# A change to a kernel

A Trainium2 kernel in Tile. Each change is traced through the code before it is run; then its result is given, and at the end why.

## The inputs

From the reference program:

~~~python
kernel_name = 'mk_cond_resid_d1_seqx_r4_d36b50'
def setup_inputs(seed: int=0):
    np.random.seed(seed)
    _w = jnp.asarray
    def _rec_inputs():
        import jax
        import jax.numpy as jnp
        _rk = jax.random.key(seed)
        x = -0.0005207 + 1.001 * jax.random.normal(jax.random.fold_in(_rk, 1), (8, 512, 256), jnp.float32)
        _lenS = 512 - jax.random.randint(jax.random.fold_in(_rk, 7), (8,), 0, max(1, 512 // 4) + 1, jnp.int32)
        _lenS2 = 512 - jax.random.randint(jax.random.fold_in(_rk, 8), (8,), 0, max(1, 512 // 4) + 1, jnp.int32)
        fside_Bx8_0 = jax.random.uniform(jax.random.fold_in(_rk, 11), (8, 8), jnp.float32, 0.0, 0.556406)
        condB_sharedgateprob = jax.random.uniform(jax.random.fold_in(_rk, 12), (8,), jnp.float32, 0.0, 0.794948)
        return (x, fside_Bx8_0, condB_sharedgateprob)
    x, fside_Bx8_0, condB_sharedgateprob = _rec_inputs()
    def _L0_cond_setup():
        import jax, jax.numpy as jnp
        import numpy as np
        E, B, S, D, F = (8, 2, 256, 256, 1024)
        key = jax.random.key(seed)
        ks = jax.random.split(key, 9)
        sc_d = 1.0 / np.sqrt(D)
        sc_f = 1.0 / np.sqrt(F)
        hidden_states = jax.random.normal(ks[0], (B, S, D), dtype=jnp.float32)
        gating_probs = jax.nn.softmax(jax.random.normal(ks[1], (B, E), dtype=jnp.float32), axis=-1)
        shared_gate_prob = jax.nn.sigmoid(jax.random.normal(ks[2], (B, 1), dtype=jnp.float32))
        Wg = jax.random.normal(ks[3], (E, D, F), dtype=jnp.float32) * sc_d
        Wu = jax.random.normal(ks[4], (E, D, F), dtype=jnp.float32) * sc_d
        Wd = jax.random.normal(ks[5], (E, F, D), dtype=jnp.float32) * sc_f
        Sg = jax.random.normal(ks[6], (D, F), dtype=jnp.float32) * sc_d
        Su = jax.random.normal(ks[7], (D, F), dtype=jnp.float32) * sc_d
        Sd = jax.random.normal(ks[8], (F, D), dtype=jnp.float32) * sc_f
        return {'hidden_states': hidden_states, 'gating_probs': gating_probs, 'shared_gate_prob': shared_gate_prob, 'Wg': Wg, 'Wu': Wu, 'Wd': Wd, 'Sg': Sg, 'Su': Su, 'Sd': Sd}
    _L0_cond_all = _L0_cond_setup()
    _L0_cond_in = {k: v for k, v in _L0_cond_all.items() if k in ('Wg', 'Wu', 'Wd', 'Sg', 'Su', 'Sd')}
    del _L0_cond_all
    return {'x': x, 'fside_Bx8_0': fside_Bx8_0, 'condB_sharedgateprob': condB_sharedgateprob, 'L0_cond_Wg': _L0_cond_in['Wg'], 'L0_cond_Wu': _L0_cond_in['Wu'], 'L0_cond_Wd': _L0_cond_in['Wd'], 'L0_cond_Sg': _L0_cond_in['Sg'], 'L0_cond_Su': _L0_cond_in['Su'], 'L0_cond_Sd': _L0_cond_in['Sd']}
~~~

## The kernel

This version passes the check below.

~~~python
from contextlib import ExitStack
import concourse.bass as bass
import concourse.tile as tile
from concourse import mybir
from concourse.bass import ts
from concourse.masks import make_identity
from concourse._compat import with_exitstack
F32 = mybir.dt.float32
AF = mybir.ActivationFunctionType
ALU = mybir.AluOpType
PSUM = bass.MemoryType.PSUM
@with_exitstack
def kernel_body(
    ctx: ExitStack,
    tc: tile.TileContext,
    x: bass.AP,
    gates: bass.AP,
    shared_gate: bass.AP,
    Wg: bass.AP,
    Wu: bass.AP,
    Wd: bass.AP,
    Sg: bass.AP,
    Su: bass.AP,
    Sd: bass.AP,
    out: bass.AP,
):
    nc = tc.nc
    B, S, D = x.shape
    E, _, F = Wg.shape
    P = 128
    HS = S // 2
    NT = S // P
    NE = E + 1
    NR = 4
    NH = B // NR
    C8 = (0.0, 0.5, -0.5, 1.0, -1.0, 2.0, -2.0, 4.0)
    CD = (0.0, 1.0, -1.0, 2.0)
    const = ctx.enter_context(tc.tile_pool(name="const", bufs=1))
    wpool = ctx.enter_context(tc.tile_pool(name="w", bufs=5))
    upool = ctx.enter_context(tc.tile_pool(name="u", bufs=4))
    fpool = ctx.enter_context(tc.tile_pool(name="wf", bufs=4))
    xpool = ctx.enter_context(tc.tile_pool(name="x4", bufs=4))
    vpool = ctx.enter_context(tc.tile_pool(name="v", bufs=3))
    pdpool = ctx.enter_context(tc.tile_pool(name="pd", bufs=4))
    hpool = ctx.enter_context(tc.tile_pool(name="h", bufs=5))
    sumpool = ctx.enter_context(tc.tile_pool(name="sum", bufs=9))
    tpool = ctx.enter_context(tc.tile_pool(name="t", bufs=1))
    apool = ctx.enter_context(tc.tile_pool(name="ap", bufs=1))
    vspool = ctx.enter_context(tc.tile_pool(name="vs", bufs=5))
    spool = ctx.enter_context(tc.tile_pool(name="s", bufs=3))
    dpool = ctx.enter_context(tc.tile_pool(name="d", bufs=5))
    udpool = ctx.enter_context(tc.tile_pool(name="ud", bufs=2))
    iopool = ctx.enter_context(tc.tile_pool(name="io", bufs=2))
    dram = ctx.enter_context(
        tc.tile_pool(name="dram", bufs=1, space=bass.MemoryType.DRAM)
    )
    ps_g = ctx.enter_context(tc.tile_pool(name="ps_g", bufs=3, space=PSUM))
    ps_o = ctx.enter_context(tc.tile_pool(name="ps_o", bufs=1, space=PSUM))
    ps_s = ctx.enter_context(tc.tile_pool(name="ps_s", bufs=1, space=PSUM))
    ident = const.tile([P, P], F32, name="ident")
    make_identity(nc, ident)
    gp = nc.gpsimd
    ve = nc.vector
    paced = [False]
    def behind_in_order(ins, name):
        tc.add_manual_dep(
            ins.ins, name,
            mybir.DependencyInfo(
                mybir.DependencyClass.NoSync, mybir.DependencyReason.DATA
            ),
        )
    def transfer(to, at):
        ins = nc.sync.dma_start(to, at)
        if paced[0]:
            traced = reversed(nc.cur_bb.bb.instructions)
            product = next(i for i in traced if i.engine == mybir.EngineType.PE)
            behind_in_order(ins, product.name)
    def mm(to, w, b, start):
        nc.tensor.matmul(to, w, b, start=start, stop=True, skip_group_check=True)
    def weights(e):
        return (Wg[e], Wu[e], Wd[e]) if e < E else (Sg, Su, Sd)
    coef = const.tile([P, NE, B], F32, name="coef")
    gt = const.tile([P, B, E], F32, name="gt")
    sgt = const.tile([P, B], F32, name="sgt")
    def load_gates():
        nc.scalar.dma_start(
            gt.rearrange("p b e -> p (b e)"),
            gates.rearrange("b e -> (b e)").partition_broadcast(P),
        )
        nc.scalar.dma_start(sgt, shared_gate.partition_broadcast(P))
    def make_coef():
        rest = const.tile([P, B], F32, name="rest")
        gp.tensor_scalar(rest, sgt, -1.0, 1.0, ALU.mult, ALU.add)
        for e in range(E):
            gp.tensor_tensor(coef[:, e, :], gt[:, :, e], rest, ALU.mult)
        gp.tensor_copy(coef[:, E, :], sgt)
    def new_po(name):
        return ps_o.tile([P, S], F32, tag="po", name=name)
    def new_stage(name):
        return ps_s.tile([P, S], F32, tag="st", name=name)
    def new_g(m, name):
        return ps_g.tile([P, S], F32, tag=f"g{m}", name=name)
    def touch_banks():
        banks = [
            pool.tile([P, S], F32, tag=tag, name=f"touch{tag}{k}")
            for pool, tag, n in (
                (ps_g, "g0", 3), (ps_g, "g1", 3), (ps_o, "po", 1), (ps_s, "st", 1)
            )
            for k in range(n)
        ]
        zero = spool.tile([P, 2 * S], mybir.dt.bfloat16, tag="sg", name="zero")[:, :S]
        ve.memset(zero, 0.0)
        warm = const.tile([P, 1], F32, name="warm")
        nc.scalar.activation(warm, ident[:, 0:1], AF.Silu)
        for bank in banks:
            nc.tensor.matmul(bank, zero[:, 0:P], zero, start=True, stop=True)
    hub_dram, form_dram = {}, {}
    hub = {}
    def dram_tile(name, shape):
        return dram.tile(shape, F32, tag=name, name=name)
    def first_rows(rows):
        for b in range(NR):
            pool = xpool if b < 2 else iopool
            xv = hub[b] = pool.tile(
                [P, 2, S], F32, tag="x4" if b < 2 else "io", name=f"xv{b}_0"
            )
            for k in (1, 0):
                pt = (new_po if k else new_stage)(f"ptx{b}_{k}")
                at = pt.rearrange("d (l t h) -> d t h l", l=4, h=32)
                for t in range(NT):
                    nc.tensor.transpose(at[:, t], rows[b][:, t, ts(k, P)], ident)
                if k == 1:
                    nc.scalar.copy(xv[:, 1], pt)
                    continue
                for s in range(2):
                    c = C8[2 * b + s]
                    if c == 0.0:
                        ve.tensor_copy(xv[:, 0, ts(s, HS)], pt[:, ts(s, HS)])
                    else:
                        ve.scalar_tensor_tensor(
                            xv[:, 0, ts(s, HS)], xv[:, 1, ts(s, HS)], -c,
                            pt[:, ts(s, HS)], ALU.mult, ALU.add,
                        )
            to = hub_dram[0, b] = dram_tile(f"xd0_{b}", [P, 2, S])
            transfer(to, xv)
            yield
    class Unit:
        pass
    units = []
    for h in range(NH):
        for e in range(NE):
            u = Unit()
            u.n, u.h, u.e = len(units), h, e
            u.opens, u.closes = e == 0, e == NE - 1
            u.name = f"{h}_{e}"
            u.WR, u.WD, u.Pt, u.Dt, u.rows, u.cols, u.HB, u.X = ({} for _ in range(8))
            u.UD, u.V, u.S = {}, {}, {}
            units.append(u)
    def half(t, s):
        return t[:, ts(s, HS)]
    def load_weights(u, b):
        t = u.WR[b] = wpool.tile([P, 2, 2, 2, P], F32, tag="w", name=f"w{u.name}_{b}")
        for m in range(2):
            transfer(
                t[:, m].rearrange("p k j f -> p k (j f)"),
                weights(u.e)[m][:, ts(b, 2 * P)].rearrange("(k p) f -> p k f", p=P),
            )
    def make_at(u, b):
        t = u.WR[b]
        first = 1 if C8[2 * b] == 0.0 else 0
        st = new_stage(f"at{u.name}_{b}").rearrange("p (m j f) -> p m j f", m=2, j=2)
        for j in range(first, 2):
            nc.scalar.mul(st[:, :, j], t[:, :, 0, j], C8[2 * b + j])
        ve.tensor_tensor(
            t[:, :, 1, first:], st[:, :, first:], t[:, :, 1, first:], ALU.add
        )
    def load_d(u, b):
        t = u.WD[b] = dpool.tile([P, 2, D], F32, tag="wd", name=f"wd{u.name}_{b}")
        transfer(
            t,
            weights(u.e)[2][2 * b * P : (2 * b + 2) * P].rearrange("(c p) d -> p c d", p=P),
        )
        if CD[b] != 0.0:
            ve.scalar_tensor_tensor(
                t[:, :, P:], t[:, :, :P], CD[b], t[:, :, P:], ALU.mult, ALU.add
            )
    def form_d(u, b, b2):
        made = u.UD[b, b2] = udpool.tile(
            [P, 2, 3, P], F32, tag="ud", name=f"ud{u.name}_{b}{b2}"
        )
        U = made[:, :, 0]
        gp.tensor_tensor(U, u.WD[b][:, :, P:], u.WD[b2][:, :, P:], ALU.subtract)
        d = CD[b] - CD[b2]
        if d != 1.0:
            gp.tensor_scalar(U, U, 1.0 / d, 0.0, ALU.mult, ALU.add)
        for r, row in enumerate((b, b2)):
            gp.tensor_tensor(made[:, :, 1 + r], U, u.WD[row][:, :, :P], ALU.subtract)
    accs = [{} for _ in range(NH)]
    def tile_of(h, key):
        accs[h][key] = apool.tile(
            [P, S], F32, tag=f"acc{key[0]}{key[1]}", name=f"acc{key[0]}{key[1]}_{h}"
        )
        return accs[h][key]
    def put(h, key, bank, s):
        acc = accs[h]
        if key not in acc:
            if s == 1.0:
                nc.scalar.copy(tile_of(h, key), bank)
            else:
                nc.scalar.mul(tile_of(h, key), bank, s)
        elif s == 1.0:
            ve.tensor_add(acc[key], bank, acc[key])
        elif s == -1.0:
            ve.tensor_sub(acc[key], acc[key], bank)
        else:
            ve.scalar_tensor_tensor(acc[key], bank, s, acc[key], ALU.mult, ALU.add)
    class Task:
        def __init__(self, u, kind, b, b2=None, k=None):
            self.u, self.kind, self.b, self.b2, self.k = u, kind, b, b2, k
            self.name = f"{kind}{b}{'' if b2 is None else b2}{'' if k is None else k}_{u.name}"
            self.bank, self.other = {}, {}
            if kind == "C":
                self.i, self.js = 2 * b + k, (2 * b2, 2 * b2 + 1)
                self.key = b, b2, k
            elif kind == "S":
                self.i, self.js = 2 * b, (2 * b + 1,)
                self.key = b, b, 0
            self.w = P * len(self.js) if kind != "H" else 0
        def load(self):
            u = self.u
            if self.kind == "H":
                if u.n:
                    t = self.xv = xpool.tile([P, 2, S], F32, tag="x4", name=f"xv{self.name}")
                    transfer(t, hub_dram[u.h, self.b])
                else:
                    self.xv = hub[self.b]
                return
            n = len(self.js)
            self.v = vpool.tile([P, n, HS], F32, tag="v", name=f"v{self.name}")
            self.vb = xpool.tile([P, 2, n, HS], F32, tag="x4", name=f"vb{self.name}")
            if (u.h, self.key) in form_dram:
                at = form_dram[u.h, self.key]
                transfer(self.v, at[:, 0])
                transfer(self.vb, at[:, 1:3])
                return
            xi, xj = hub[self.b], hub[self.js[0] // 2]
            si = self.i % 2
            vi, Bi = half(xi[:, 0], si), half(xi[:, 1], si)
            if n == 2:
                ve.tensor_tensor(
                    self.v, vi.unsqueeze(1).to_broadcast([P, 2, HS]),
                    xj[:, 0].rearrange("p (j s) -> p j s", j=2), ALU.subtract,
                )
            else:
                ve.tensor_tensor(self.v[:, 0], vi, half(xj[:, 0], 1), ALU.subtract)
            for q, j in enumerate(self.js):
                d = C8[self.i] - C8[j]
                ve.scalar_tensor_tensor(
                    self.vb[:, 0, q], half(xj[:, 1], j % 2), d, self.v[:, q],
                    ALU.mult, ALU.add,
                )
                ve.scalar_tensor_tensor(
                    self.vb[:, 1, q], Bi, -d, self.v[:, q], ALU.mult, ALU.subtract
                )
            at = form_dram[u.h, self.key] = dram_tile(
                f"xf{u.h}_{''.join(map(str, self.key))}", [P, 3, n, HS]
            )
            transfer(at[:, 0], self.v)
            transfer(at[:, 1:3], self.vb)
        def form_u(self):
            u, n = self.u, len(self.js)
            at_i = u.WR[self.b][:, :, 1, self.i % 2]
            t = self.U = upool.tile([P, 2, n, P], F32, tag="u", name=f"u{self.name}")
            st = new_stage(f"su{self.name}").rearrange("p (q m f) -> p m q f", m=2, q=2)
            for q, j in enumerate(self.js):
                d = C8[self.i] - C8[j]
                if d == 1.0:
                    nc.scalar.copy(st[:, :, q], at_i)
                else:
                    nc.scalar.mul(st[:, :, q], at_i, 1.0 / d)
            for q, j in enumerate(self.js):
                d = C8[self.i] - C8[j]
                at_j = u.WR[j // 2][:, :, 1, j % 2]
                ve.scalar_tensor_tensor(
                    t[:, :, q], at_j, -1.0 / d, st[:, :, q], ALU.mult, ALU.add
                )
        def form_w(self, r):
            u, n = self.u, len(self.js)
            if n == 1:
                if r == 0:
                    t = self.Ws = fpool.tile([P, 2, 2, P], F32, tag="wf", name=f"w{self.name}")
                    gp.tensor_tensor(
                        t, self.U.to_broadcast([P, 2, 2, P]),
                        u.WR[self.b][:, :, 0], ALU.subtract,
                    )
                    self.W = t[:, :, 0:1], t[:, :, 1:2]
                return
            if r == 0:
                self.W = []
            t = fpool.tile([P, 2, 2, P], F32, tag="wf", name=f"w{self.name}_{r}")
            a_i = u.WR[self.b][:, :, 0, self.i % 2].unsqueeze(2).to_broadcast([P, 2, 2, P])
            gp.tensor_tensor(
                t, self.U, a_i if r == 0 else u.WR[self.b2][:, :, 0], ALU.subtract
            )
            self.W.append(t)
        def seed(self, m):
            if self.kind == "H":
                return
            u = self.u
            if self.kind == "S":
                if m == 0:
                    return
                bank = self.bank[0] = new_g(1, f"b{self.name}")
                p = u.Pt[self.b]
                bank = bank.rearrange("p (m s) -> p m s", m=2)
                nc.scalar.copy(bank, p[:, :, HS:])
                ve.tensor_sub(bank, bank, p[:, :, :HS])
                return
            bank = self.bank[m] = new_g(m, f"b{self.name}_{m}")
            nc.scalar.copy(bank, u.Pt[self.b2][:, m])
            pi = u.Pt[self.b][:, m, ts(self.k, HS)]
            bank = bank.rearrange("p (j s) -> p j s", j=2)
            ve.tensor_sub(bank, bank, pi.unsqueeze(1).to_broadcast([P, 2, HS]))
        def stage1(self, m):
            u = self.u
            if self.kind == "H":
                t, xv = u.WR[self.b], self.xv
                bank = self.bank[m] = new_g(m, f"b{self.name}_{m}")
                for j in range(2):
                    mm(half(bank, j), t[:, m, 0, j], half(xv[:, 0], j), j == 0)
                if m == 0:
                    u.Pt[self.b] = pdpool.tile([P, 2, S], F32, tag="P", name=f"P{self.name}")
                    u.Dt[self.b] = pdpool.tile([P, 2, S], F32, tag="D", name=f"D{self.name}")
                nc.scalar.copy(u.Pt[self.b][:, m], bank)
            elif self.kind == "S":
                if m:
                    return
                bank = self.bank[0]
                for n in range(2):
                    mm(half(bank, n), self.U[:, n, 0], self.v[:, 0], False)
            else:
                bank = self.bank[m]
                for q in range(2):
                    mm(half(bank, q), self.U[:, m, q], self.v[:, q], False)
        def take(self, m):
            if self.kind == "C":
                other = self.other[m] = new_g(m, f"o{self.name}_{m}")
                ve.tensor_sub(other, self.u.Dt[self.b2][:, m], self.bank[m])
            elif self.kind == "S" and m:
                bank, other = self.bank[0], self.other[0]
                ve.tensor_sub(
                    other.rearrange("p (m s) -> p m s", m=2),
                    self.u.Dt[self.b][:, :, HS:],
                    bank.rearrange("p (m s) -> p m s", m=2),
                )
        def silu(self, bank):
            s = spool.tile([P, S], F32, tag="sg", name=f"sg{self.name}_{nc.next_id() if False else len(sgs)}")
            sgs.append(0)
            nc.scalar.activation(s, bank, AF.Silu)
            return s
        def feature(self, to, s, row, bank):
            b = NR * self.u.h + row
            ve.scalar_tensor_tensor(
                to, s, coef[:, self.u.e, b : b + 1], bank, ALU.mult, ALU.mult
            )
        def stage2(self, m, r):
            u, b, b2 = self.u, self.b, self.b2
            if self.kind == "H":
                if r:
                    return
                t, xv, bank = u.WR[b], self.xv, self.bank[m]
                for j in range(2):
                    mm(half(bank, j), t[:, m, 1, j], half(xv[:, 1], j), False)
                if m == 0:
                    self.sg = self.silu(bank)
                else:
                    R = u.rows[b] = sumpool.tile([P, 2, S], F32, tag="sum", name=f"r{b}_{u.name}")
                    diag = R.rearrange("p e (h s) -> p (e h) s", h=2)[:, 0:4:3]
                    self.feature(
                        diag, self.sg.rearrange("p (h s) -> p h s", h=2), b,
                        bank.rearrange("p (h s) -> p h s", h=2),
                    )
                nc.scalar.copy(u.Dt[b][:, m], bank)
            elif self.kind == "S":
                if m == 0:
                    return
                bank = self.other[0] if r == 0 else self.bank[0]
                for n in range(2):
                    mm(half(bank, n), self.W[r][:, n, 0], self.vb[:, r, 0], False)
                if r == 1:
                    as2 = bank.rearrange("p (m s) -> p m s", m=2)
                    ve.tensor_add(as2, as2, u.Dt[b][:, :, :HS])
                s = spool.tile([P, S], F32, tag="sg", name=f"sg{self.name}_{r}")[:, :HS]
                nc.scalar.activation(s, half(bank, 0), AF.Silu)
                R = u.rows[b]
                self.feature(half(R[:, r], 1 - r), s, b, half(bank, 1))
            else:
                bank = self.other[m] if r == 0 else self.bank[m]
                for q in range(2):
                    mm(half(bank, q), self.W[r][:, m, q], self.vb[:, r, q], False)
                if r == 1:
                    as2 = bank.rearrange("p (j s) -> p j s", j=2)
                    ve.tensor_add(
                        as2, as2,
                        u.Dt[b][:, m, ts(self.k, HS)].unsqueeze(1).to_broadcast([P, 2, HS]),
                    )
                if m == 0:
                    s = spool.tile([P, S], F32, tag="sg", name=f"sg{self.name}_{r}")
                    nc.scalar.activation(s, bank, AF.Silu)
                    self.other["s", r] = s
                    return
                s = self.other["s", r]
                for key in ((b, b2), (b2, b)):
                    if key not in u.HB:
                        u.HB[key] = hpool.tile(
                            [P, 2, S], F32, tag="h", name=f"h{key[0]}{key[1]}_{u.name}"
                        )
                if r == 0:
                    self.feature(u.HB[b, b2][:, self.k], s, b2, bank)
                else:
                    self.feature(
                        u.HB[b2, b][:, :, ts(self.k, HS)],
                        s.rearrange("p (j s) -> p j s", j=2), b,
                        bank.rearrange("p (j s) -> p j s", j=2),
                    )
        def finish(self):
            u, b, b2 = self.u, self.b, self.b2
            if self.kind != "C" or self.k == 0:
                return
            t = u.X[b, b2] = tpool.tile([P, 2, S], F32, tag="t", name=f"X{b}{b2}_{u.name}")
            for q in range(2):
                st = new_stage(f"sx{b}{b2}{q}_{u.name}")
                nc.scalar.copy(st, u.HB[b2, b][:, q])
                ve.tensor_sub(t[:, q], st, u.HB[b, b2][:, q])
            for what in (("c", b2, (b, b2)), ("c", b, (b2, b)), ("r", b, (b, b2)), ("r", b2, (b2, b))):
                sums.append((u, *what))
    sgs = []
    sums = []
    def add_sum():
        u, which, n, at = sums.pop(0)
        if which == "r":
            gp.tensor_tensor(u.rows[n], u.rows[n], u.HB[at], ALU.add)
            return
        first = n not in u.cols
        if first:
            u.cols[n] = sumpool.tile([P, 2, S], F32, tag="sum", name=f"c{n}_{u.name}")
        gp.tensor_tensor(
            u.cols[n], u.rows[n] if first else u.cols[n], u.HB[at], ALU.add
        )
    def flush_sums(u, n):
        while any(w is u and k == n for w, _, k, _ in sums):
            add_sum()
    kept = {}
    def keep(u, key):
        kept[u.h, key] = dram_tile(f"kept{u.h}{key[0]}{key[1]}", [P, S])
        transfer(kept[u.h, key], accs[u.h][key])
    def carried_dram(u, name, b, b2):
        key = u.h, (name, b, b2)
        if key not in kept:
            kept[key] = dram_tile(f"k{u.h}{name}{b}{b2}", [P, S])
        return kept[key]
    def load_carried(u, name, b, b2):
        t = u.V[name, b, b2] = vspool.tile(
            [P, S], F32, tag="vs", name=f"{name}{b}{b2}_{u.name}"
        )
        if not u.opens:
            transfer(t, carried_dram(u, name, b, b2))
    late = []
    def close_late():
        while late:
            V, b, b2 = late.pop(0)
            acc = accs[-1]
            gp.tensor_tensor(acc["b", b2], acc["b", b2], V, ALU.subtract)
            gp.tensor_tensor(acc["b", b], acc["b", b], V, ALU.add)
    def last(u):
        return u.closes and u.h + 1 == NH
    def pair(u, b, b2):
        d = CD[b] - CD[b2]
        bank = {}
        def fill(name):
            bank[name] = new_po(f"{name}{b}{b2}_{u.name}")
            if not u.opens:
                nc.scalar.copy(bank[name], u.V[name, b, b2])
        def products(name, form, at):
            o, t = bank[name], u.V[name, b, b2]
            for n in range(2):
                mm(o, u.UD[b, b2][:, n, form], at()[:, n], u.opens and n == 0)
            if not last(u):
                nc.scalar.copy(t, o)
                transfer(carried_dram(u, name, b, b2), t)
            elif name == "R":
                put(u.h, ("B", b2), o, d)
                nc.scalar.copy(t, o)
            elif name == "S":
                put(u.h, ("B", b), o, -d)
                ve.tensor_sub(u.V["R", b, b2], u.V["R", b, b2], o)
            else:
                ve.tensor_add(u.V["R", b, b2], o, u.V["R", b, b2])
                late.append((u.V["R", b, b2], b, b2))
        groups = (
            ("R", 1, lambda: u.HB[b, b2]), ("S", 2, lambda: u.HB[b2, b]),
            ("T", 0, lambda: u.X[b, b2]),
        )
        return [
            (lambda n=n: fill(n), lambda n=n, f=f, at=at: products(n, f, at))
            for n, f, at in groups
        ]
    def row_sums(u, b):
        key, acc, bank = ("b", b), accs[u.h], {}
        def fill():
            close_late()
            flush_sums(u, b)
            bank["p"] = new_po(f"p{b}_{u.name}")
            bank["full"] = key in acc
            if bank["full"]:
                nc.scalar.copy(bank["p"], acc[key])
        def first():
            po, full = bank["p"], bank["full"]
            for n in range(2):
                mm(po, u.WD[b][:, n, :P], u.rows[b][:, n], not full and n == 0)
            nc.scalar.copy(acc[key] if full else tile_of(u.h, key), po)
            if u.closes and not last(u):
                keep(u, key)
        def second():
            po, full = bank["q"], bank["fullB"]
            for n in range(2):
                mm(po, u.WD[b][:, n, P:], u.cols[b][:, n], not full and n == 0)
            key = "B", b
            nc.scalar.copy(acc[key] if full else tile_of(u.h, key), po)
            if u.closes and not last(u):
                keep(u, ("B", b))
        def fill_q():
            key = "B", b
            bank["q"] = new_po(f"q{b}_{u.name}")
            bank["fullB"] = key in acc
            if key in acc:
                nc.scalar.copy(bank["q"], acc[key])
        return [(fill, first), (fill_q, second)]
    def squares(a, b, q):
        return a[b].rearrange("s (k q d) -> q s k d", k=2, d=32)[q]
    def load_turned(to, b):
        at = x[b].rearrange("(c r t) d -> r t c d", r=32, t=NT)
        for k in (1, 0):
            for q in range(4):
                yield transfer(
                    to[:, k].rearrange("p (t c d) -> p t c d", t=NT, d=32)[ts(q, 32)],
                    at[:, :, :, ts(4 * k + q, 32)],
                )
    def io_tile(name):
        return iopool.tile([P, 2, S], F32, tag="io", name=name)
    def prepare(h):
        for b in range(NR):
            to = hub_dram[h, b] = dram_tile(f"xd{h}_{b}", [P, 2, S])
            rows, both = io_tile(f"xin{b}_{h}"), io_tile(f"xt{b}_{h}")
            yield from load_turned(rows, NR * h + b)
            yield
            yield
            for k in (1, 0):
                ve.transpose(both[:, k], rows[:, k])
                yield
            for s in range(2):
                c = C8[2 * b + s]
                if c != 0.0:
                    ve.scalar_tensor_tensor(
                        both[:, 0, ts(s, HS)], both[:, 1, ts(s, HS)], -c,
                        both[:, 0, ts(s, HS)], ALU.mult, ALU.add,
                    )
                yield
            transfer(to, both)
            yield
        for b in range(NR):
            t = io_tile(f"sf{b}_{h}")
            transfer(t, hub_dram[h, b])
            yield
            yield
            d = C8[2 * b] - C8[2 * b + 1]
            v = t[:, 0, 0:HS]
            gp.tensor_tensor(v, v, t[:, 0, HS:], ALU.subtract)
            nc.scalar.mul(t[:, 1, HS:], t[:, 1, HS:], d)
            nc.scalar.mul(t[:, 1, :HS], t[:, 1, :HS], -d)
            yield
            gp.tensor_tensor(t[:, 1, HS:], t[:, 1, HS:], v, ALU.add)
            gp.tensor_tensor(t[:, 1, :HS], t[:, 1, :HS], v, ALU.subtract)
            yield
            to = form_dram[h, (b, b, 0)] = dram_tile(f"xf{h}_{b}{b}0", [P, 3, 1, HS])
            for n, at in enumerate((v, t[:, 1, HS:], t[:, 1, :HS])):
                transfer(to[:, n, 0], at)
            yield
        for b, b2 in PAIRS:
            for k in range(2):
                i, js = 2 * b + k, (2 * b2, 2 * b2 + 1)
                ti, tj = io_tile(f"fi{b}{b2}{k}_{h}"), io_tile(f"fj{b}{b2}{k}_{h}")
                transfer(tj, hub_dram[h, b2])
                for n in range(2):
                    transfer(
                        ti[:, :, ts(n, HS)], hub_dram[h, b][:, :, ts(k, HS)]
                    )
                yield
                yield
                v = ti[:, 0]
                gp.tensor_tensor(v, v, tj[:, 0], ALU.subtract)
                for q, j in enumerate(js):
                    d = C8[i] - C8[j]
                    nc.scalar.mul(half(tj[:, 1], q), half(tj[:, 1], q), d)
                    nc.scalar.mul(half(ti[:, 1], q), half(ti[:, 1], q), -d)
                yield
                gp.tensor_tensor(tj[:, 1], tj[:, 1], v, ALU.add)
                yield
                gp.tensor_tensor(ti[:, 1], ti[:, 1], v, ALU.subtract)
                yield
                to = form_dram[h, (b, b2, k)] = dram_tile(f"xf{h}_{b}{b2}{k}", [P, 3, 2, HS])
                for n, at in enumerate((v, tj[:, 1], ti[:, 1])):
                    transfer(to[:, n], at.rearrange("p (j s) -> p j s", j=2))
                yield
    def close_rows(h):
        for i in range(NR):
            y = io_tile(f"y{i}_{h}")
            for r in range(2):
                transfer(y[:, r], kept[h, ("bB"[r], i)])
            yield
            for b, b2 in PAIRS:
                if i not in (b, b2):
                    continue
                s, d = 1.0 if i == b else -1.0, CD[b] - CD[b2]
                vs = io_tile(f"vs{i}_{b}{b2}_{h}")
                transfer(vs[:, 0], kept[h, ("T", b, b2)])
                transfer(vs[:, 1], kept[h, ("S", b, b2)])
                yield
                yield
                ve.tensor_sub(vs[:, 0], vs[:, 0], vs[:, 1])
                yield
                if i == b:
                    ve.scalar_tensor_tensor(
                        y[:, 1], vs[:, 1], -d, y[:, 1], ALU.mult, ALU.add
                    )
                    yield
                transfer(vs[:, 1], kept[h, ("R", b, b2)])
                yield
                yield
                ve.tensor_add(vs[:, 0], vs[:, 0], vs[:, 1])
                yield
                if i == b2:
                    ve.scalar_tensor_tensor(
                        y[:, 1], vs[:, 1], d, y[:, 1], ALU.mult, ALU.add
                    )
                    yield
                ve.scalar_tensor_tensor(y[:, 0], vs[:, 0], s, y[:, 0], ALU.mult, ALU.add)
                yield
            if CD[i] != 0.0:
                ve.scalar_tensor_tensor(
                    y[:, 1], y[:, 0], -CD[i], y[:, 1], ALU.mult, ALU.add
                )
                yield
            t = io_tile(f"to{i}_{h}")
            for r in range(2):
                ve.transpose(t[:, r], y[:, r])
                yield
            xr = y.rearrange("p a (c d) -> p (a c) d", d=32).rearrange(
                "p (c k) d -> p c k d", k=2
            )
            for q in range(4):
                transfer(xr[ts(q, 32)], squares(x, NR * h + i, q))
                yield
            yield
            for r in range(2):
                gp.tensor_tensor(
                    xr[:, :, r], t[:, r].rearrange("p (c d) -> p c d", d=32), xr[:, :, r],
                    ALU.add,
                )
                yield
            for q in range(4):
                transfer(squares(out, NR * h + i, q), xr[ts(q, 32)])
                yield
    def load_back(b):
        t = hpool.tile([P, NT, D], F32, tag="h", name=f"back{b}")
        transfer(t, x[NR * (NH - 1) + b].rearrange("(p t) d -> p t d", t=NT))
        return t
    def turn_back(b, back):
        acc = accs[-1]
        if CD[b] != 0.0:
            put(NH - 1, ("B", b), acc["b", b], -CD[b])
        for c in range(2):
            bank = new_g(c, f"row{b}_{c}")
            rows = bank.rearrange("p (t d) -> p t d", t=2)
            for n, (t, r) in enumerate(((0, 0), (1, 0), (0, 1), (1, 1))):
                nc.tensor.matmul(
                    rows[:, t, ts(r, P)], acc["bB"[r], b][:, ts(2 * c + t, P)], ident,
                    start=n == 0, stop=True, is_transpose=True, skip_group_check=True,
                )
            ve.tensor_add(back[:, 2 * c : 2 * c + 2], rows, back[:, 2 * c : 2 * c + 2])
            at = out[NR * (NH - 1) + b].rearrange("(p t) d -> p t d", t=NT)
            transfer(at[:, 2 * c : 2 * c + 2], back[:, 2 * c : 2 * c + 2])
        yield
    PAIRS = ((0, 1), (0, 2), (1, 2), (0, 3), (1, 3), (2, 3))
    def unit_tasks(u, nxt):
        for what in "01a H2 01b S2 02a 02b 12a H3 12b S3 03a 03b +H0 13a +S0 13b +H1 23a +S1 23b".split():
            at = u
            if what[0] == "+":
                at, what = nxt, what[1:]
                if at is None:
                    continue
            if what[0] in "HS":
                yield Task(at, what[0], int(what[1]))
            else:
                yield Task(at, "C", int(what[0]), int(what[1]), "ab".index(what[2]))
    tasks = [Task(units[0], k, b) for k, b in (("H", 0), ("H", 1), ("S", 0), ("S", 1))]
    for u in units:
        nxt = units[u.n + 1] if u.n + 1 < len(units) else None
        tasks += unit_tasks(u, nxt)
    place = {t.name: n for n, t in enumerate(tasks)}
    LOAD, FORM = 2, 2
    before, form_at = {}, {}
    def at_step(n, what):
        before.setdefault(max(n, 0), []).append(what)
    for n, t in enumerate(tasks):
        u = t.u
        if t.kind == "H":
            at_step(n - 6, lambda u=u, t=t: load_weights(u, t.b))
            at_step(n - 3, lambda u=u, t=t: make_at(u, t.b))
        at_step(n - LOAD, t.load)
        if t.kind != "H":
            form_at.setdefault(max(n - FORM, 0), []).append(t.form_u)
            at_step(n, lambda t=t: t.form_w(0))
            at_step(n, lambda t=t: t.form_w(1))
    DOWN = {
        4: "01", 5: "01", 6: "01", 8: "02", 9: "02 02", 10: "12", 11: "12", 12: "12",
        13: "03", 14: "03", 15: "03", 16: "r0 r0", 17: "13", 18: "13 13", 19: "r1", 20: "r1 23",
        21: "23 23", 23: "r2 r2", 27: "r3 r3",
    }
    FORM_D = {(0, 1): 2, (0, 2): 6, (1, 2): 8, (0, 3): 11, (1, 3): 15, (2, 3): 18}
    LOAD_D = (-5, -3, 1, 4)
    down_at = {}
    for u in units:
        base = place[f"C010_{u.name}"]
        streams = {}
        for what in ("r0", "r1", "r2", "r3", "01", "02", "12", "03", "13", "23"):
            streams[what] = (
                row_sums(u, int(what[1])) if what[0] == "r"
                else pair(u, int(what[0]), int(what[1]))
            )
        for n, groups in DOWN.items():
            for w in groups.split():
                down_at.setdefault(base + n, []).append(streams[w].pop(0))
                if w[0] != "r":
                    name = "TSR"[len(streams[w])]
                    at_step(
                        base + n - 2,
                        lambda u=u, name=name, w=w: load_carried(u, name, int(w[0]), int(w[1])),
                    )
        for (b, b2), n in FORM_D.items():
            at_step(base + n, lambda u=u, b=b, b2=b2: form_d(u, b, b2))
        for b, n in enumerate(LOAD_D):
            at_step(base + n, lambda u=u, b=b: load_d(u, b))
    HAND = {mybir.EngineType.PE, mybir.EngineType.Pool}
    by_hand = ExitStack()
    by_hand.enter_context(tc.manual_schedule(engines=HAND))
    touch_banks()
    load_gates()
    rows = []
    for b in range(NR):
        t = hpool.tile([P, NT, D], F32, tag="h", name=f"xin{b}")
        transfer(t, x[b].rearrange("(p t) d -> p t d", t=NT))
        rows.append(t)
    for _ in first_rows(rows):
        pass
    make_coef()
    aside = [prepare(1), close_rows(0)]
    for n in range(max(max(down_at), len(tasks)) + 1):
        nxt = tasks[n] if n < len(tasks) else None
        cur = tasks[n - 1] if 0 < n <= len(tasks) else None
        u = (cur or nxt or tasks[-1]).u
        for what in before.pop(n, ()):
            what()
        if n == 4:
            paced[0] = True
        ahead = tasks[n + 1] if n + 1 < len(tasks) else None
        for fill, _ in down_at.get(n, ()):
            if fill:
                fill()
        for m in range(2):
            if nxt:
                nxt.stage1(m)
            if cur:
                cur.stage2(m, 0)
            for _, g in down_at.get(n, ())[m : m + 1]:
                g()
            if m and nxt and nxt.kind == "S":
                nxt.other[0] = new_g(1, f"o{nxt.name}")
            if m and ahead:
                ahead.seed(1)
            if cur:
                cur.stage2(m, 1)
            if nxt:
                nxt.take(m)
            if ahead and m == 0:
                ahead.seed(0)
            if m == 0:
                for form in form_at.pop(n, ()):
                    form()
            if sums:
                add_sum()
            if u.n >= 1:
                side = aside[0] if u.h == 0 else aside[1] if u.n > NE else None
                if side is not None:
                    next(side, None)
        if cur:
            cur.finish()
        if u.closes and u.h + 1 < NH and cur and cur.name.startswith("C23"):
            for _ in aside[0]:
                pass
    for _ in aside[1]:
        pass
    close_late()
    backs = [load_back(b) for b in range(NR)]
    for b in range(NR):
        for _ in turn_back(b, backs[b]):
            pass
    by_hand.close()
_INS = [
    "x",
    "fside_Bx8_0",
    "condB_sharedgateprob",
    "L0_cond_Wg",
    "L0_cond_Wu",
    "L0_cond_Wd",
    "L0_cond_Sg",
    "L0_cond_Su",
    "L0_cond_Sd",
]
_OUTS = [((8, 512, 256), "float32")]
def kernel(**inputs):
    import numpy as _np
    import concourse.bacc as _bacc
    import concourse.tile as _tile
    from concourse import mybir as _mybir
    from concourse.bass_utils import run_bass_kernel_spmd as _run
    nc = _bacc.Bacc("TRN2", target_bir_lowering=False, num_devices=1)
    arrays, args = {}, []
    for name in _INS:
        a = _np.ascontiguousarray(inputs[name])
        arrays[f"in_{name}_dram"] = a
        args.append(nc.dram_tensor(f"in_{name}_dram", a.shape, _mybir.dt.from_np(a.dtype), kind="ExternalInput").ap())
    for i, (shape, dtype) in enumerate(_OUTS):
        dt = _mybir.dt.from_np(_np.dtype(dtype))
        args.append(nc.dram_tensor(f"out_{i}_dram", shape, dt, kind="ExternalOutput").ap())
    with _tile.TileContext(nc) as tc:
        kernel_body(tc, *args)
    r = _run(nc, [arrays], core_ids=[0])
    got = tuple(r.results[0][f"out_{i}_dram"] for i in range(len(_OUTS)))
    return got[0]
~~~

## The check

Each version is built for the chip and then run in the instruction-level simulator with its race detector on. The run must end, and the outputs must be finite and agree with the reference within bounds. A version can fail by a data race, a semaphore race, a deadlock, NaN or inf, wrong values, a read of memory that it has not written, or a refusal by the build. The simulator fills memory that was never written with NaN and refuses most reads of bytes that still belong to an earlier tile. Tile gives a tile its slot at its first write; tiles of one tag take their slots in the order in which the code first writes them, while other ready work may be reordered; a deadlock over slots is found when the kernel is built. The race detector takes semaphore waits and drains, with what follows from them, as order. Queue order serves between TensorE's matmuls and transposes, except in the row-tile case below; on another engine it does not order a compute instruction's write after an earlier compute instruction's read, whatever the distance. It also counts as data races, when nothing orders them, two engines on one PSUM bank and 32-partition quadrant, reads included; two matmuls from different row tiles of one tiling mode into one bank and quadrant; and two Pool instructions in which different Q7 cores both read or both write the same 16 partitions, the cores being counted from each operand's start partition. A wait on an engine's compute instruction covers its earlier compute instructions. Most reads of SBUF or PSUM bytes last written under another tensor's name are refused, padding included.

## Change 1, to the kernel above

~~~diff
--- before.py
+++ after.py
@@ -723,12 +723,12 @@
             at_step(n, lambda t=t: t.form_w(0))
             at_step(n, lambda t=t: t.form_w(1))
     DOWN = {
-        4: "01", 5: "01", 6: "01", 8: "02", 9: "02 02", 10: "12", 11: "12", 12: "12",
-        13: "03", 14: "03", 15: "03", 16: "r0 r0", 17: "13", 18: "13 13", 19: "r1", 20: "r1 23",
-        21: "23 23", 23: "r2 r2", 27: "r3 r3",
+        4: "01", 5: "01", 6: "01", 8: "02", 9: "02", 10: "02 12", 11: "12", 12: "12",
+        13: "03 03", 14: "03", 15: "r0 r0", 17: "13 13", 18: "13", 19: "r1", 20: "r1",
+        21: "23", 22: "23 23", 23: "r2", 24: "r2", 27: "r3", 28: "r3",
     }
     FORM_D = {(0, 1): 2, (0, 2): 6, (1, 2): 8, (0, 3): 11, (1, 3): 15, (2, 3): 18}
-    LOAD_D = (-5, -3, 1, 4)
+    LOAD_D = (-5, -2, 2, 6)
     down_at = {}
     for u in units:
         base = place[f"C010_{u.name}"]
@@ -774,16 +774,25 @@
         if n == 4:
             paced[0] = True
         ahead = tasks[n + 1] if n + 1 < len(tasks) else None
-        for fill, _ in down_at.get(n, ()):
-            if fill:
-                fill()
+        groups = down_at.get(n, [])
+        if len(groups) > 2:
+            raise ValueError(n)
+        if groups:
+            groups[0][0]()
         for m in range(2):
             if nxt:
                 nxt.stage1(m)
+            def group():
+                for _, products in groups[m : m + 1]:
+                    products()
+                    for fill, _ in groups[m + 1 :]:
+                        fill()
+            if cur and cur.kind == "S" and m:
+                group()
             if cur:
                 cur.stage2(m, 0)
-            for _, g in down_at.get(n, ())[m : m + 1]:
-                g()
+            if not (cur and cur.kind == "S" and m):
+                group()
             if m and nxt and nxt.kind == "S":
                 nxt.other[0] = new_g(1, f"o{nxt.name}")
             if m and ahead:
~~~

### Trace

1. The diff, hunk by hunk.
 - `DOWN` moves groups: the third 02 goes to 10 (before 12's first), 03 to 13 13 14, r0 to 15, 13 to 17 17 18, 23 to 21 22 22, r2 to 23 and 24, r3 to 27 and 28. It touches tags `po`, `vs`, `ud`, `t`, `h`, `sum`.
 - `LOAD_D` moves the loads to -5, -2, 2, 6. It touches tag `wd`.
 - The loop fills only group 0 up front. The next fill follows the previous products, and for a cur of kind S the m=1 group goes before `stage2`. It touches `po` and the TensorE order.

2. Group counts. R, S, T need three each: 01 at 4,5,6; 02 at 8,9,10; 12 at 10,11,12; 03 at 13,13,14; 13 at 17,17,18; 23 at 21,22,22. Each r stream has two. `"TSR"[len(streams[w])]` still gives R, S, T. `unit_tasks` yields 20 tasks, so 23, 24, 27, 28 fall on offsets 3, 4, 7, 8 of the next unit. Step 4 holds [r2 second, R01] and step 8 holds [r3 second, R02]. No step holds three, so `raise ValueError(n)` never fires. The range includes `max(down_at)`, so offset 28 of the last unit runs.

3. Is each group called once? At m=0 the second condition is true for every kind. At m=1 with S the first call runs and the second does not; otherwise only the second does. `groups[m + 1 :]` at m=0 fills group 1, at m=1 nothing. `m` is read at the immediate call. Each fill precedes its products.

4. Are the inputs ready? At step k cur is task k-1. X01 is finished at 3, X02 at 6, X12 at 9, X03 at 12, X13 at 16, X23 at 20. First uses are 4, 8, 10, 13, 17, 21. `FORM_D` is 2, 6, 8, 11, 15, 18, before each. WD2 loads at 2 for the form at 6, and WD3 at 6 for the form at 11. All writers come first in the trace.

5. Tag `wd`, 5 slots. The next unit's WD0 loads at 15 into the fifth slot; WD3 of the unit before ended at 8. The next WD1 at 18 takes WD0's slot, whose last reader is r0 at 15. The next WD2 at 22 follows r1 at 20, and the next WD3 at 26 follows r2 at 24. No load precedes its release.

6. Tag `ud`, 2 slots. 03 is formed at 11 on Pool, whose order is by hand, and takes the slot of 02, whose last product is now 10. 13 at 15 follows 12's end at 12. 23 at 18 follows 14. The next 01 at 22 takes 13's slot (18), and the next 02 at 26 takes 23's (22). Pool never waits for a TensorE product that stands later in the trace.

7. Tag `t`, one slot. T02 reads X02 at step 10, m=0, yet `finish` of 12b at step 9 writes X12. In the old code T02 was at 9, m=1, ahead of that. Does a cycle arise? The write `ve.tensor_sub(t[:, q], st, ...)` waits for X02's release, hence for T02. The stage slot is held too, since the q=0 copy sits in `st`, so the q=1 copy on ScalarE waits. T02 needs UD02 (step 6), X02 (step 6), its V load (step 8), and its fill `nc.scalar.copy(bank[name], u.V[...])`, with `po` free after S02 at 9. Ahead of T02 on TensorE in step 10 is only 03a's `stage1(0)`. That needs U from `form_u` at step 8 and a seed from step 9, m=0; S3's `stage2(0, 0)` returns. None of these uses the stage slot after the finish.

8. The remaining danger is ScalarE order: the T02 fill is traced after the q=1 stage copy. Only TensorE and Pool are in `HAND`; on ScalarE ready work may pass work that is not ready. The fill belongs to tag `po`, so the first-write order of `st` does not hold it. It passes, T02 runs, X12 follows. Other X writes: 03 at 12 comes after T12 in the same step, 13 at 16 after 14, 23 at 20 after 18, the next 01 at 23 after 22, the next 02 at 6 after T01 at 6. Only X12 is inverted, and it costs time.

9. Tag `h`, 5 slots. Pairs appear at 1, 5, 7, 11, 14, 18. HB02 and HB20 end with the products at 8 and 9 and their sums. At 11 HB12, HB21 and the two new ones make four. The delayed X12 reads HB12 and HB21 and ends with T02 at 10. At 21, HB23 and HB32 (read until 22) and two new make four.

10. Tag `sum`, 9 slots. At 8: previous cols3, rows 0 to 3 and cols 0 to 2 are eight. At 13: eight of this unit and the next rows0 are nine, which fits, as the previous cols3 ended at 8. Rows1 of the next unit at 17 follows r0 at 15. `flush_sums(u, 0)` at 15 comes after 03's sums were appended at 12; r1 at 19 comes after 16, r2 at 23 after 20. All contributions are present.

11. Tag `vs`, 5 slots, last unit. R tiles stay until `close_late`. R01 closes at 7 (r3 of the unit before). At 11, R02, R12, S12, T12 are live with R03 making five; S03 waits for S12's fill at 11, traced later, but nothing before that fill needs S03. At 15 R13 and S13 load before `close_late` in the trace: R02, R12, R03, R13, S13 are five, T03 having ended at 14. No cycle.
 In unit 0 the V tiles of S23 and T23 are first written at 22 by products, after the next unit's R01 load in `before` at 22. R01 takes a slot and the other two still find slots; no wait turns back.

12. Lost updates in `acc`? `fill_q` copies acc B into the bank and `second` writes it back, so a `put` to that key between them would be lost. At 15 and at steps 4 and 8 the q fill directly precedes its products, with no put between. S23's put to B2 at 22 precedes r2's second at 24. R23's put to B3 at 21 precedes 28. `close_late` changes only `b` keys and runs before the copy in `fill`; T23 is added to `late` at 22 and closed at 23.

13. S steps: 4, 10, 15, 19. Moving the group ahead of S's W products needs nothing those make. At 10 R12 uses HB12 from step 9 and `po` after T02's copy. The `po` tag has one slot, and each fill now follows the previous products, which is looser than before. All of these tiles get their waits from Tile, so no access is unordered.

14. Weighing. No fault was followed to an end. The riskiest new access is X12's write into the single `t` slot, traced before T02 reads X02. It is closed by `nc.scalar.copy(bank[name], u.V[name, b, b2])` being ready independently of the stage slot, on an engine outside `HAND`. If that fails, the build finds a deadlock. The forecast is a pass.

Verdict before the run: it passes the check (chance of passing: 82 in 100).

### Result

The version passed the check.

## Why change 1 passed

A near version deadlocked:

~~~text
DeadlockException: Deadlock detected!
Tile q2_0_0_1670 (needed by I-1675, InstMatmult from kernel.py::79) is waiting for a slot of tag 'po' of pool 'ps_o' (bufs=1); all of that tag's slots are held by R01_0_1_1671.
Tile wd0_1_3_1667 (needed by I-1668, InstDMACopy from kernel.py::73) is waiting for a slot of tag 'wd' of pool 'd' (bufs=5); all of that tag's slots are held by wd0_0_2_419, wd0_0_3_578, wd0_1_0_1191, wd0_1_1_1292, wd0_1_2_1493.
Tile bC021_0_1_1_1704 (needed by I-1705, InstTensorCopy from kernel.py::320) is waiting for a slot of tag 'g1' of pool 'ps_g' (bufs=3); all of that tag's slots are held by bC020_0_1_1_1637, bS2_0_1_1593, oS2_0_1_1636.
[cut]
~~~

From that version to this one:

~~~diff
--- before.py
+++ after.py
@@ -729,5 +729,5 @@
     }
     FORM_D = {(0, 1): 2, (0, 2): 6, (1, 2): 8, (0, 3): 11, (1, 3): 15, (2, 3): 18}
-    LOAD_D = (-5, -3, 1, 4)
+    LOAD_D = (-5, -2, 2, 6)
     down_at = {}
     for u in units:
@@ -775,22 +775,23 @@
             paced[0] = True
         ahead = tasks[n + 1] if n + 1 < len(tasks) else None
-        for fill, _ in down_at.get(n, ()):
-            if fill:
-                fill()
+        groups = down_at.get(n, [])
+        if len(groups) > 2:
+            raise ValueError(n)
+        if groups:
+            groups[0][0]()
         for m in range(2):
             if nxt:
                 nxt.stage1(m)
-            groups = down_at.get(n, ())
-            if m == 0 and len(groups) > 2:
-                raise ValueError(groups)
-            groups = [g for _, g in groups[m : m + 1]]
+            def group():
+                for _, products in groups[m : m + 1]:
+                    products()
+                    for fill, _ in groups[m + 1 :]:
+                        fill()
             if cur and cur.kind == "S" and m:
-                for g in groups:
-                    g()
-                groups = []
+                group()
             if cur:
                 cur.stage2(m, 0)
-            for g in groups:
-                g()
+            if not (cur and cur.kind == "S" and m):
+                group()
             if m and nxt and nxt.kind == "S":
                 nxt.other[0] = new_g(1, f"o{nxt.name}")
~~~

The easiest place to break is a step that pairs an old unit's row sum with the next unit's first pair. By the new `DOWN`, offset 24 of unit 0_0 is offset 4 of unit 0_1, so that step holds q2_0_0, then R01_0_1.

In unit 0_0 the accumulator has no `"B", 2` key yet. `if key in acc:` in `fill_q` is false, so its fill writes nothing, and the first write of q2_0_0 is its matmul. Unit 0_1 does not open, so the fill of R01 does write: `nc.scalar.copy(bank[name], u.V[name, b, b2])`.

The near version ran both fills before any products. By the task's rule that a slot is given at first write, in code order, R01 took the only `po` slot. The message shows it: q2_0_0_1670 waits at I-1675, held out by R01_0_1_1671. R01's products stand behind that matmul on hand-ordered TensorE, which closes the cycle.

Here only `groups[0][0]()` runs first, and `for fill, _ in groups[m + 1 :]` follows `products()`. So q2's matmul comes before R01's copy. q3_0_0 with R02_0_1 at offset 28 is kept right in the same way.

The `wd` wait is likely a consequence: at offset 4 a sixth tile wanted a slot while q2 still had to read wd0_0_2. `LOAD_D` now loads it at 6. No run separates the two edits.

The earlier kernel also filled up front, but its `DOWN` never paired groups of two units in one step.

On a chip. No chip run of this version is shown, and a pass in the simulator leaves that open.

The trace in hindsight. The forecast was right, but its reasons only partly cover the risk. Step 13 decides it with "each fill now follows the previous products", yet calls this merely "looser than before". It misses that q2_0_0 has an empty fill, and step 2 lists the exact pair without testing it.

Step 8 is false: "23 at 20 after 18" and "Only X12 is inverted". The last unit has 16 tasks, because `if at is None` skips four. There X13 is finished at 14 and X23 at 16, before T13 reads X13 at 18. Step 4's "X13 at 16, X23 at 20" fails for that unit too, and so does step 9's "11, 14, 18": there the last two pairs appear at 13 and 15.

The pass settles the doubts over the single `t` slot: neither inversion deadlocks the build. Step 8's reordering on ScalarE was an argument, not shown by a message.

To carry over. When groups that share a one-slot tag are moved into one step, list each tile's real first write for the first unit as well: where a fill is empty there and a later tile's fill writes before the earlier tile's products, the slot goes to the later tile, whose products may stand behind the earlier one on a hand-ordered engine.
